# A change to a kernel

A Trainium2 kernel in raw Bass. Each change is traced through the code before it is run; then its result is given, and at the end why.

## The inputs

The reference program's inputs, by name, type and shape:

~~~text
x: float32 [4, 256, 256]
ctx_512: float32 [4, 256, 64]
mask_SxS2_bk1: bool [256, 256]
mask_BxS2_bf0: bool [4, 256]
L0_attn_wq: float32 [256, 2048]
L0_attn_wk: float32 [256, 512]
L0_attn_wv: float32 [256, 512]
L0_attn_wo: float32 [2048, 256]
L0_xattn_Wq: float32 [64, 64]
L0_xattn_bq: float32 [64]
L0_xattn_Wk: float32 [64, 64]
L0_xattn_bk: float32 [64]
L0_ffn_weight: float32 [256, 256]
L0_ffn_scale: float32 [256]
L0_ffn_expert_masks: float32 [32, 256, 256]
L0_ffn_router_w: float32 [32, 256]
~~~

## The kernel

This version passes the check below. Parts that the changes do not touch are left out, as marked.

~~~python
import concourse.bass as bass
from concourse import mybir
from contextlib import ExitStack
B, S, H = 4, 256, 256
NH, NG, D = 16, 4, 128
HG = NH // NG
CHUNK, NCH, TOPK = 32, 8, 4
E_N = 32
CTX = 64
P = 128
KC = H // P
TT = S // P
NT = B * TT
STEPS = NG * 2
NA = NT - TT
EXTRA = NA - 1
SEGS = EXTRA + E_N
ROW = 264
# ... lines 19 to 24 left out
USES = {0: ["K", "Q", "V0", "V1"], 1: ["Q"], 2: ["K", "Q"], 3: ["Q"],
        4: ["K", "Q"], 5: ["Q"], 6: ["K", "Q"], 7: ["Q"]}
USE0 = {l: sum(len(USES[m]) for m in range(l)) for l in range(9)}
ROPE0 = {l: sum(u in ("K", "Q") for m in range(l) for u in USES[m]) for l in range(9)}
N_USE, N_ROPE, PRE = USE0[8], ROPE0[8], 3
SLICES = ["K", "Q0", "V", "Q1", "O0", "Q2", "Q3", "O1", "O2", "O3"]
LATE_HI = {0: 6, 1: 7, 2: 8, 3: 9}
# ... lines 32 to 43 stand in the diff
    ALU, ACT, AX = mybir.AluOpType, mybir.ActivationFunctionType, mybir.AxisListType
    with ExitStack() as ctx:
        def sb(name, shape, dt=fp32):
            return ctx.enter_context(nc.sbuf_tensor(name, shape, dt))
        def pb(name, shape, dt=fp32):
            return ctx.enter_context(nc.psum_tensor(name, shape, dt))
        def sem(name):
            return ctx.enter_context(nc.semaphore(name))
        experts = sb("experts", [P, E_N, KC, H], fp16)
        exp_flat = experts[:, :, :, :].rearrange("p e k o -> p (e k o)")
        spill = sb("spill", [P, 2048])
        early = sb("early", [P, 3072])
# ... lines 56 to 61 left out
        rows = sb("rows", [P, NT, ROW])
        xscore = sb("xscore", [P, NT, ROW])
        xnrow = sb("xnrow", [P, TT, H])
        xnT_hi = sb("xnT_hi", [P, KC, S], f32r)
        xnT_lo = sb("xnT_lo", [P, KC, S], f32r)
        qs = sb("qs", [P, 2, 2, 2, S])
        qt, swap = qs[:, 0], qs[:, 1]
        kt = sb("kt", [P, 2, S + NCH])
        values = sb("values", [P, TT, NG * D])
        pp = sb("pp", [P, 4, 384])
# ... lines 72 to 74 left out
        tab_sb = sb("tab_sb", [P, 4, S])
        cos_sb, sin_sb, cosq_sb, sinq_sb = (tab_sb[:, i] for i in range(4))
        con_all = sb("con_all", [P, 256 + P])
        con, id_sb = con_all[:, 0:256], con_all[:, 256:256 + P]
        id_bf = sb("id_bf", [P, P], bf16)
        ct_bf = sb("ct_bf", [P, 3, P], bf16)
        cau_bf, tri_bf = ct_bf[:, 0], ct_bf[:, 1:3]
# ... lines 82 to 88 stand in the diff
        last_yT = sb("last_yT", [P, 2, TT, P])
        last_y = sb("last_y", [P, TT, H])
        last_oh = sb("last_oh", [P, TT * E_N], bf16)
        smask_sb = sb("smask_sb", [P, TT, S], u8)
        kmask_sb = sb("kmask_sb", [P, B, S], u8)
# ... lines 94 to 98 left out
        iota_s = ffn_sb[:, KC * (H + E_N):KC * (H + E_N) + S]
        tern = ffn_sb[:, 0:KC * H].rearrange("p (k o) -> p k o", k=KC)
        rw_sb = ffn_sb[:, KC * H:KC * (H + E_N)].rearrange("p (k e) -> p k e", k=KC)
        tern_flat = tern[:, :, :].rearrange("p k o -> p (k o)")
        tern_h = sb("tern_h", [P, KC * H], fp16)
        fs_sb = sb("fs_sb", [P, H])
# ... lines 105 to 111 stand in the diff
        idxx = sb("idxx", [P, TT, 8], u32)
        xqk = setup_in[:, 1024:3072].rearrange("p (a n) -> p a n", a=2)
        oh = xnrow[:, 0, 0:NA * E_N // 2].bitcast(bf16)
# ... lines 115 to 127 stand in the diff
        bound = con[:, 144:151]
        eps2, neg_half2 = con[:, 176:178], con[:, 178:180]
        token = con[:, 160:168]
# ... lines 131 to 145 left out
        exp_q = small[:, 240:240 + NA]
        edge_e = small[:, 248:248 + EXTRA]
        place = small[:, 256:256 + NA]
        tile_f = small[:, 264:264 + E_N]
        rw_sum = small[:, 304:336]
# ... lines 151 to 153 left out
        banks = pb("banks", [P, 8, 512])
        proj = banks[:, 0:2]
        sc = banks[:, 2:6]
        ot = banks[:, 6]
# ... lines 158 to 165 stand in the diff
        normed_rows_ready, xnT_in_bank, xnT_hi_ready, xnT_lo_ready = sem("normed_rows_ready"), sem("xnT_in_bank"), sem("xnT_hi_ready"), sem("xnT_lo_ready")
        proj_filled, proj_read_by_act, proj_read_by_dve = sem("proj_filled"), sem("proj_read_by_act"), sem("proj_read_by_dve")
        sin_part_ready, rotation_done, chunk_sums_ready = sem("sin_part_ready"), sem("rotation_done"), sem("chunk_sums_ready")
        recips_ready = sem("recips_ready")
        scores_ready, row_min_ready, exp_ready, probs_ready = sem("scores_ready"), sem("row_min_ready"), sem("exp_ready"), sem("probs_ready")
        probsT_in_bank, probsT_ready = sem("probsT_in_bank"), sem("probsT_ready")
        product_in_bank, oT_hi_ready, oT_lo_ready, output_added = sem("product_in_bank"), sem("oT_hi_ready"), sem("oT_lo_ready"), sem("output_added")
        dve_softmax, dve_ternary, dve_norm, dve_post = sem("dve_softmax"), sem("dve_ternary"), sem("dve_norm"), sem("dve_post")
        x1_ready, x1_normed, x2_ready, cross_scored = sem("x1_ready"), sem("x1_normed"), sem("x2_ready"), sem("cross_scored")
        cross_max_ready, cross_exp_ready, x2_normed, x2T_in_bank = sem("cross_max_ready"), sem("cross_exp_ready"), sem("x2_normed"), sem("x2T_in_bank")
        x2T_ready = sem("x2T_ready")
        top_found, top_indexed = sem("top_found"), sem("top_indexed")
        logits_in_bank, logits_read, expert_ready, logit_exp_ready = sem("logits_in_bank"), sem("logits_read"), sem("expert_ready"), sem("logit_exp_ready")
        row_facts_ready, unit_ready = sem("row_facts_ready"), sem("unit_ready")
        x_rest_loaded, consts_loaded, tables_loaded, ffn_loaded = sem("x_rest_loaded"), sem("consts_loaded"), sem("tables_loaded"), sem("ffn_loaded")
        causal_loaded = sem("causal_loaded")
        mask_bias_ready, pace = sem("mask_bias_ready"), sem("pace")
        var_eps_ready, var_eps2_ready = sem("var_eps_ready"), sem("var_eps2_ready")
        stats_ready, rstd_ready, stats2_ready, rstd2_ready = sem("stats_ready"), sem("rstd_ready"), sem("stats2_ready"), sem("rstd2_ready")
        key_masks_loaded, experts_ready = sem("key_masks_loaded"), sem("experts_ready")
# ... lines 186 to 193 stand in the diff
        def use(b, l, name):
            return PRE + N_USE * b + USE0[l] + USES[l].index(name)
        def bank(l, name):
            return (PRE + USE0[l] + USES[l].index(name)) % 2
        def rope(b, l, name):
            return PRE + N_ROPE * b + ROPE0[l] + (0 if name == "K" or l % 2 else 1)
# ... lines 200 to 202 left out
        def batches(eng, body):
# ... lines 204 to 206 left out
            body(B - 1, False, True)
        def w(name, part):
            t = w_hi if part == 0 else w_lo
            return t[:, SLICES.index(name), :]
        PARTS = ((0, 0), (0, 1), (1, 0))
        def load_seg(engine, table, a, b, top):
# ... lines 213 to 220 stand in the diff
            copy(dst, src).then_inc(done, 1)
        block = ctx.enter_context(nc.Block())
        def read_back(eng, m):
            eng.dma_start(xscore[:, 2 * m:2 * m + 2, :], scratch[2 * m * P:2 * (m + 1) * P].rearrange("(i p) n -> p i n", p=P)).then_inc(back[m], 16)
        @block.sync
        def _(sp):
# ... lines 227 to 232 left out
            sp.dma_start(rows[:, 0:TT, 0:H], xr[:, 0:TT]).then_inc(x0_loaded, 16)
            load_w(0)
            load_w(1)
            sp.dma_start(tab_sb[:, :, :].rearrange("p a s -> p (a s)"), tables).then_inc(tables_loaded, 16)
            for i in range(2, len(SLICES)):
                load_w(i)
                if i == 3:
                    sp.dma_start(rows[:, TT:NT, 0:H], xr[:, TT:NT]).then_inc(x_rest_loaded, 16)
            sp.wait_ge(tl["scattered"], 16 * NA)
            for m in range(NA // 2):
                read_back(sp, m)
            sp.wait_ge(lb["scattered"], 16 * TT)
            sp.dma_start(xscore[:, NA:NT, :], scratch[NA * P:NT * P].rearrange("(i p) n -> p i n", p=P)).then_inc(lb["back"], 16)
            sp.wait_ge(lb["back"], 16)
        @block.gpsimd
        def _(pool):
            def inverse_std(mv_, rstd_, s_in, n, s_out, s_add):
                pool.wait_ge(s_in, n)
                nc.gpsimd.tensor_tensor(rstd_, mv_[:, :, 1], eps2, ALU.add).then_inc(s_add, 1)
# ... lines 252 to 273 left out
            def load_masks(i):
                pool.wait_ge(w_lo_ready, i + 1)
                pool.dma_start(experts[:, 4 * i:4 * i + 4].rearrange("p e k o -> p (e k o)"),
                               masks[:, 4 * i * KC * H:4 * (i + 1) * KC * H]).then_inc(masks_loaded, 16)
            load_masks(0)
            load_masks(1)
            def body(b, first, last):
                for l in range(STEPS):
# ... lines 282 to 301 left out
                    if last and l == 2:
                        inverse_std(mv2, rstd2, stats2_ready, 2 * (b - 1) + 2, rstd2_ready, var_eps2_ready)
                    if l == 0:
# ... lines 305 to 310 stand in the diff
                    if l == 3 and not last:
                        inverse_std(mv, rstd, stats_ready, b + 2, rstd_ready, var_eps_ready)
                    if not first and l in ((1,) if last else (1, 4)):
# ... lines 314 to 316 left out
            def scatters(i0, i1):
                pool.wait_ge(tl["places"], 1)
                for i in range(i0, i1):
                    nc.gpsimd.indirect_dma_start(scratch, bass.IndirectOffsetOnAxis(slot_u[:, i:i + 1], 0),
# ... lines 321 to 326 stand in the diff
                n_.then_inc(tl["normed"], 1)
            def cross_scores(p):
                pool.wait_ge(x1_normed, p + 1)
                if isinstance(p, int) and p == 0:
                    pool.wait_ge(setup_by_act, 8)
                nc.gpsimd.tensor_tensor(post[:, :, :], post[:, :, :], xscore[:, bass.ds(TT * p, TT), 0:S], ALU.mult).then_inc(cross_scored, 1)
                pool.wait_ge(cross_scored, 2 * p + 1)
                pool.wait_ge(mask_bias_ready, 2 * p + 2)
                nc.gpsimd.tensor_tensor(post[:, :, :], post[:, :, :], bias_x[:, :, :], ALU.add).then_inc(cross_scored, 1)
# ... lines 336 to 341 left out
            for i in range(NA, NT):
                nc.gpsimd.indirect_dma_start(scratch, bass.IndirectOffsetOnAxis(slot_u[:, i:i + 1], 0),
                                             rows[:, i, :], None).then_inc(lb["scattered"], 16)
            pool.wait_ge(tl["tokens"], 1)
            for i in range(NT):
                pool.wait_ge(tl["finished"], i + 1)
                nc.gpsimd.indirect_dma_start(out, bass.IndirectOffsetOnAxis(tok_u[:, i:i + 1], 0),
                                             xscore[:, i, 0:H], None).then_inc(tl["written"], 16)
            pool.wait_ge(tl["written"], 16 * NT)
        @block.scalar
        def _(act):
# ... lines 353 to 355 left out
            def split_hi(i):
                act.wait_ge(weight_loaded[i], 16)
                nc.scalar.activation(w_hi[:, i, :], raw[SLICES[i]], ACT.Copy).then_inc(w_hi_ready, 1)
            def copy_ot(dst, s_):
                nc.scalar.activation(dst, ot[:, :], ACT.Copy).then_inc(s_, 1)
            def halves(i, r, n_, bk, width):
                act.wait_ge(proj_filled, n_ + 1)
                need(act, rotation_done, r - 1)
                src = proj[:, bk, 0:width * S].rearrange("p (h s) -> p h s", h=width)
# ... lines 365 to 387 left out
            def body(b, first, last):
                for l in range(STEPS):
# ... lines 390 to 402 left out
                    if not (first and l == 0):
# ... lines 404 to 406 left out
                        nc.scalar.activation(pT[:, :, :], sc[:, 2 * qq:2 * qq + 2, 0:384], ACT.Copy).then_inc(probsT_ready, 1)
# ... lines 408 to 433 left out
                    if l == 0:
                        for i, name in enumerate(("V0", "V1")):
                            act.wait_ge(proj_filled, use(b, 0, name) + 1)
                            nc.scalar.activation(values[:, i, :], proj[:, bank(0, name), :], ACT.Copy).then_inc(proj_read_by_act, 1)
                    if last and l == AT_LOGITS:
# ... lines 439 to 448 stand in the diff
                    late = isinstance(p, int) and p >= B - 2
                    for t in range(TT):
                        i = nc.scalar.activation(post[:, t, :], post[:, t, :], ACT.Exp, bias=xnm[:, t:t + 1],
                                                 scale=rstd2[:, t:t + 1] if late else 1.0, accum_out=xsum[:, t:t + 1])
                    i.then_inc(cross_exp_ready, 1)
                if l == 6:
                    act.wait_ge(x2T_in_bank, p + 1)
                    nc.scalar.activation(post[:, :, :].rearrange("p k s -> p (k s)"), x2T[:, :], ACT.Copy).then_inc(x2T_ready, 1)
                if l == 7:
                    act.wait_ge(expert_ready, p + 1)
                    for t in range(TT):
                        i = nc.scalar.activation(logit[:, t, :], logit[:, t, :], ACT.Exp, bias=lnm[:, t:t + 1],
                                                 scale=rstd2[:, t:t + 1] if isinstance(p, int) and p == LAST else 1.0, accum_out=lsum[:, t:t + 1])
# ... lines 462 to 469 stand in the diff
            sorted_hi(0)
            act.wait_ge(probsT_in_bank, V)
            act.wait_ge(product_in_bank, V - 1)
            nc.scalar.activation(pT[:, :, :], sc[:, 2:4, 0:384], ACT.Copy).then_inc(probsT_ready, 1)
# ... lines 474 to 480 left out
            act.wait_ge(x2_normed, B)
            nc.scalar.activation(last_rows[:, :, 0, :], last_y[:, :, :], ACT.Copy, scale=XN_UNIT).then_inc(lb["rows_hi"], 1)
            post_act(LAST, 7)
            act.wait_ge(lb["x_in_bank"], 1)
            act.wait_ge(lb["cleared"], 1)
            copy_last_x(lambda to, src: nc.scalar.activation(to, src, ACT.Copy), 0, lb["x_copied"])
        @block.vector
        def _(dve):
            def tt(out_, a, b_, op):
                return nc.vector.tensor_tensor(out_, a, b_, op)
            def carrier():
                dve.sem_inc(pace, 1)
            class Chain:
                def __init__(self, s, per):
                    self.s, self.per, self.base, self.n = s, per, 0, 0
                def at(self, base):
# ... lines 497 to 581 left out
            def softmax_max(v, l):
# ... lines 583 to 585 left out
                dve.wait_ge(scores_ready, v + 1)
# ... lines 587 to 592 left out
                mark = s2[:, :, MARK0:MARK0 + 16]
# ... lines 594 to 598 left out
                for h in range(2):
                    view = s2[:, h, P:384].rearrange("p (n c) -> p n c", c=CHUNK)
                    nc.vector.tensor_tensor_reduce(out=view, in0=view, in1=selb[:, h].unsqueeze(2).to_broadcast([P, NCH, CHUNK]),
                                                       scale=1.0, scalar=3.0e38, op0=ALU.add, op1=ALU.min, accum_out=nm[q][:, 2 + h:3 + h]).then_inc(row_min_ready, 1)
# ... lines 603 to 605 left out
            def ot_lo(v1):
                dve.wait_ge(oT_hi_ready, v1 + 1)
                tt(oT_lo[:, :, :].rearrange("p k s -> p (k s)"), ot[:, :], oT_hi[:, :, :].rearrange("p k s -> p (k s)").bitcast(fp32),
                   ALU.subtract).then_inc(oT_lo_ready, 1)
            def body(b, first, last):
                for l in range(STEPS):
                    v = b * STEPS + l
# ... lines 613 to 629 stand in the diff
                                if name == "K":
                                    g = (l // 2 + 1) % NG
                                    times_cos(use(b, l, name), bank(l, name), 1, kt[:, g % 2:g % 2 + 1, 0:S])
# ... lines 633 to 664 left out
                    if last and l == AT_LOGITS:
                        take_logits(b - 1, proj[:, bank(4, "K"), :])
                        post_dve(b - 1, 7)
                        one_hot()
                    if last and l == AT_TABLES:
                        sort_tables()
# ... lines 671 to 678 stand in the diff
                dve.wait_ge(logit_exp_ready, p + 1)
                nc.vector.tensor_scalar(lsum, lsum, XN_UNIT, None, ALU.mult).then_inc(unit_ready, 1)
                dve.wait_ge(unit_ready, p + 1)
                nc.vector.reciprocal(rows[:, bass.ds(TT * p, TT), 257:258].rearrange("p t a -> p (t a)"), lsum).then_inc(row_facts_ready, 1)
            def centre_logits():
                dve.wait_ge(logits_in_bank, B)
                dve.wait_ge(stats2_ready, 2 * B)
                dve.wait_ge(lb["rw_sum"], 1)
# ... lines 687 to 695 left out
            def post_dve(p, l):
                base = p * POST_N
                r2 = rows[:, bass.ds(TT * p, TT), 0:H]
                if l == 1:
                    dve.wait_ge(output_added, STEPS * (p + 1))
                    tt(r2, r2, y[:, :, :], ALU.add).then_inc(x1_ready, 1)
# ... lines 702 to 704 left out
                if l == 0:
                    if isinstance(p, int) and p == 0 or not isinstance(p, int):
                        dve.wait_ge(key_masks_loaded, 32)
                    tt(bias_x[:, :, :], smask_sb[:, :, :], kmask_sb[:, bass.ds(p, 1), :].to_broadcast([P, TT, S]), ALU.max).then_inc(mask_bias_ready, 1)
# ... lines 709 to 752 left out
                if l == 7:
# ... lines 754 to 766 left out
                    nc.vector.tensor_scalar(rows[:, bass.ds(TT * p, TT), 256:257].rearrange("p t a -> p (t a)"), idxx[:, :, 0],
                                            float(E_N - 1), None, ALU.min).then_inc(expert_ready, 1)
# ... lines 769 to 776 left out
            ends = run3[:, :, NA - 1]
            def one_hot():
# ... lines 779 to 781 left out
                dve.wait_ge(expert_ready, B - 1)
                tt(oh3, rows[:, 0:NA, 256].unsqueeze(2).to_broadcast([P, NA, E_N]), iota_e.unsqueeze(1).to_broadcast([P, NA, E_N]),
                   ALU.is_equal).then_inc(tl["onehot"], 1)
            def sort_places():
                top_weight(B - 2)
                tc.wait()
                dve.wait_ge(tl["counts"], 1)
                n = NA * E_N
                tc(nc.vector.tensor_tensor_scan(run[:, 0:n], ot[:, 0:n], zero_row, 0.0, ALU.add, ALU.add))
                i = tt(place_w[:, 0:n], ot[:, n:2 * n], run[:, 0:n], ALU.add)
                tc.count(i)
                dve.wait_ge(tl["chain"], tc.n)
                dve.sem_inc(tl["ranked"], 1)
# ... lines 795 to 805 stand in the diff
                tc.count(nc.vector.scalar_tensor_tensor(edge_c, ends.unsqueeze(1).to_broadcast([P, EXTRA, E_N]), 0.0,
                                                        bound[:, 0:EXTRA].unsqueeze(2).to_broadcast([P, EXTRA, E_N]), ALU.add, ALU.is_lt))
                tc(nc.vector.scalar_tensor_tensor(tile_c, bound[:, 0:EXTRA].unsqueeze(1).to_broadcast([P, E_N - 1, EXTRA]), 0.0,
# ... lines 809 to 875 stand in the diff
            tt(last_oh.rearrange("p (e i) -> p i e", i=TT), rows[:, NA:NT, 256].unsqueeze(2).to_broadcast([P, TT, E_N]),
               iota_e.unsqueeze(1).to_broadcast([P, TT, E_N]), ALU.is_equal).then_inc(lb["onehot"], 1)
            dve.wait_ge(lb["rows_hi"], 1)
            nc.vector.scalar_tensor_tensor(last_rows[:, :, 1, :], last_y[:, :, :], XN_UNIT, last_rows[:, :, 0, :],
                                           ALU.mult, ALU.subtract).then_inc(lb["rows_lo"], 1)
            dve.wait_ge(lb["counts"], 1)
            lc(nc.vector.tensor_tensor_scan(last_run, ot[:, 0:TT * E_N], zero_row[:, 0:TT * E_N], 0.0, ALU.add, ALU.add))
            dve.wait_ge(lb["counts"], 2)
# ... lines 884 to 886 left out
            for t in range(TT):
                nc.vector.tensor_scalar(perm[:, t, :], iota_s, last_place[:, t:t + 1], None, ALU.is_equal).then_inc(lb["perm"], 1)
# ... lines 889 to 891 left out
            lc.count(nc.vector.tensor_reduce(last_edge, last_low, AX.X, ALU.add))
            lc(nc.vector.scalar_tensor_tensor(last_i[:, 1:E_N], last_ends[:, 0:E_N - 1], 2.0, last_start[:, 1:E_N], ALU.mult, ALU.add))
            nc.vector.tensor_copy(last_i[:, E_N:E_N + 1], last_edge).then_inc(lb["tables"], 1)
            top_weight(LAST)
            dve.wait_ge(row_facts_ready, B)
            nc.vector.tensor_scalar(slot_u[:, NA:NT], last_place, float(NA * P), None, ALU.add).then_inc(lb["slots"], 1)
# ... lines 898 to 917 stand in the diff
            spare = [sc[:, 2, :], sc[:, 3, :], y[:, :, :].rearrange("p t n -> p (t n)"), ot[:, :]]
            def transposes(src, bank_):
                for t in range(TT):
                    for kc in range(KC):
                        i = nc.tensor.transpose(bank_[:, kc * S + t * P:kc * S + (t + 1) * P], src[:, t, kc * P:(kc + 1) * P], id_sb[:, :])
# ... lines 923 to 930 left out
            transposes(xnrow, ot).then_inc(xnT_in_bank, 1)
# ... lines 932 to 1018 left out
            def body(b, first, last):
                for l in range(STEPS):
# ... lines 1021 to 1056 left out
                    if l == 5 and not last:
                        pe.wait_ge(normed_rows_ready, b + 2)
                        pe.wait_ge(proj_read_by_act, use(b, 6, "K") - 1)
                        pe.wait_ge(proj_read_by_dve, dve_seen(use(b, 6, "K"), b, 6, "K"))
                        transposes(xnrow, proj[:, bank(6, "K"), :]).then_inc(xnT_in_bank, 1)
# ... lines 1062 to 1069 left out
                    if last and l == AT_LOGITS:
                        pe.wait_ge(x2_normed, b)
                        pe.wait_ge(proj_read_by_act, use(b, 4, "K") - 1)
                        pe.wait_ge(proj_read_by_dve, dve_seen(use(b, 4, "K"), b, 4, "K"))
                        transposes(post, proj[:, bank(4, "K"), :]).then_inc(x2T_in_bank, 1)
                    if not (first and l == 0):
                        if not first and not last and l == 7:
                            pe.wait_ge(logits_read, b + 1)
                        if last and l == AT_COUNTS:
                            pe.wait_ge(tl["ranked"], 1)
                        if l == 1:
                            pe.wait_ge(proj_read_by_act, use(b, 0, "V1") + 1)
                        weigh(v - 1, ((l - 1) % STEPS) // 2)
                    if last and l == AT_LOGITS:
                        pe.wait_ge(x2T_ready, b)
                        token_logits(proj[:, bank(4, "K"), :])
# ... lines 1086 to 1095 stand in the diff
                    if first and l == 7:
                        pe.wait_ge(w_lo_ready, len(SLICES))
                    if l == 0:
# ... lines 1099 to 1118 left out
            def sort_counts(v):
                n = NA * E_N
                pe.wait_ge(tl["onehot"], 1)
                pe.wait_ge(oT_hi_ready, v)
                pe.wait_ge(oT_lo_ready, v)
                mm(ot[:, 0:n], tri_bf[:, 1], oh, start=True, stop=True)
                mm(ot[:, n:2 * n], tri_bf[:, 0], oh, start=True, stop=True).then_inc(tl["counts"], 1)
            def router_sums():
                pe.wait_ge(lb["ones"], 1)
                pe.wait_ge(proj_read_by_act, PRE + N_USE * LAST + USE0[5])
                pe.wait_ge(proj_read_by_dve, PRE + N_ROPE * LAST + ROPE0[5])
# ... lines 1130 to 1232 stand in the diff
    import numpy as np
    import concourse.bacc as bacc
    from concourse.bass_utils import run_bass_kernel_spmd
# ... lines 1236 to 1280 left out
~~~

## The check

Each version is built for the chip and then run in the instruction-level simulator with its race detector on. The run must end, and the outputs must be finite and agree with the reference within bounds. A version can fail by a data race, a semaphore race, a deadlock, NaN or inf, wrong values, a read of memory that it has not written, or a refusal by the build. The simulator fills memory that was never written with NaN and refuses most reads of bytes that still belong to an earlier tile.

## Change 1, to the kernel above

~~~diff
--- before.py
+++ after.py
@@ -32,12 +32,11 @@
 LATE_LO = {0: 5, 1: 6, 2: 7, 3: 8, 4: 9}
 XN_UNIT = 2048.0
 LAST = B - 1
-RING = 22
+WIDE = 4 * P * NA
 LAST_POST = {0: 0, 1: 1, 2: 4, 3: 7}
 AT_LOGITS, AT_COUNTS, AT_TABLES, AT_COLUMNS = 3, 4, 5, 6
-HALVES = (4, 6)
-STAGED_AT = {"product": 2, "x1": 5, "exp": 9, "std": 13, "logits": 17, "perm": 17}
-MULTIPLIED_AT = {"product": 2, "rows": 9, "logits": 10, "counts": 14, "perm": 16, "starts": 17}
+HALVES = (6, 3)
+TIMES_AT = {"product": 2, "rows": SEGS, "logits": SEGS, "counts": SEGS + 6, "perm": SEGS + 10}
 def program(nc, x, ctxT, smask, kmask, wq, wk, wv, wo, xw, ffw, ffscale, masks, tables, consts, causal, out, scratch):
     fp32, f32r, bf16, fp16 = mybir.dt.float32, mybir.dt.float32r, mybir.dt.bfloat16, mybir.dt.float16
     u32, i32, u8 = mybir.dt.uint32, mybir.dt.int32, mybir.dt.uint8
@@ -82,7 +81,6 @@
         post = sb("post", [P, TT, H])
         bias_x = sb("bias_x", [P, TT, H], bf16)
         zeros_bf = sb("zeros_bf", [P, 512], bf16)
-        expT = sb("expT", [P, NA * P], fp16)
         last_rows = sb("last_rows", [P, TT, 2, H], fp16)
         perm = sb("perm", [P, TT, S], fp16)
         last_x = sb("last_x", [P, KC, 4 * S], fp16)
@@ -105,7 +103,7 @@
         ctx_sb = setup_in[:, 0:1024]
         slot_u = sb("slot_u", [P, NT], u32)
         tok_u = sb("tok_u", [P, NT], u32)
-        seg_i = sb("seg_i", [P, 3, E_N], i32)
+        seg_i = sb("seg_i", [P, 2, E_N], i32)
         last_i = sb("last_i", [P, E_N + 1], i32)
         ct_f = probs[:, 0, :]
         lg8x = sb("lg8x", [P, TT, 8])
@@ -115,13 +113,13 @@
         zero_row = zeros_bf[:, :].bitcast(fp32)[:, 0:NA * E_N]
         work = spill
         run, place_w, expert_w, tile_w = (work[:, i * 256:(i + 1) * 256] for i in range(4))
-        sortedT = qs[:, :, :, :, :].rearrange("p a b c s -> p (a b c s)").bitcast(fp16)[:, 0:4 * NA * P].rearrange("p (x k n) -> p x k n", x=2, k=KC)
-        stage_in = [spill[:, 0:6 * H], tab_sb[:, :, :].rearrange("p a s -> p (a s)"), values[:, :, :].rearrange("p a n -> p (a n)"),
-                    pp[:, :, :].rearrange("p a n -> p (a n)"), kt[:, 0, 0:S], kt[:, 1, 0:S]]
-        stage_x = [part[:, i:i + H].bitcast(fp16).rearrange("p (x k n) -> p x k n", x=2, k=KC) for part in stage_in for i in range(0, part.shape[1], H)]
-        stage_m = early[:, :].bitcast(fp16)[:, 0:SEGS * P].rearrange("p (j n) -> p j n", j=SEGS)
-        weighted = early[:, 0:NT * H].rearrange("p (i n) -> p i n", i=NT)
-        row_pairs = (xnrow, spill[:, NA * H:(NA + 2) * H].rearrange("p (i n) -> p i n", i=2), early[:, 2560:3072].rearrange("p (i n) -> p i n", i=2))
+        scratch_f = qs[:, :, :, :, :].rearrange("p a b c s -> p (a b c s)")
+        sortedT = early[:, :].bitcast(fp16).rearrange("p (k n) -> p k n", k=KC)
+        sorted_tiles = early[:, :].bitcast(fp16).rearrange("p (k t n x) -> p k t n x", k=KC, t=NA, x=2)
+        sorted_yT = [part.rearrange("p (i n) -> p i n", i=NA) for part in (tab_sb[:, :, :].rearrange("p a s -> p (a s)")[:, 0:NA * P],
+                                                                          values[:, :, :].rearrange("p a n -> p (a n)")[:, 0:NA * P])]
+        weighted = spill[:, 0:NT * H].rearrange("p (i n) -> p i n", i=NT)
+        row_pairs = (xnrow, spill[:, NA * H:(NA + 2) * H].rearrange("p (i n) -> p i n", i=2), scratch_f[:, 0:512].rearrange("p (i n) -> p i n", i=2))
         cand = con[:, 0:7]
         ncand = con[:, 8:15]
         iota_e = con[:, 72:104]
@@ -158,8 +156,10 @@
         y_flat = banks[:, 7]
         y = y_flat.rearrange("p (t n) -> p t n", t=TT)
         sums_flat = banks[:, :, :].rearrange("p b n -> p (b n)")[:, 0:NA * H]
+        wide_flat = banks[:, 0:NA, :].rearrange("p b n -> p (b n)")
         sort_bank = (0, 1, 3)
-        last_bank = (3, 4)
+        last_bank = (6, 7)
+        out_bank = (5, 6)
         x0_loaded, cross_loaded, masks_loaded = sem("x0_loaded"), sem("cross_loaded"), sem("masks_loaded")
         weight_loaded = [sem(f"weight_loaded{i}") for i in range(len(SLICES))]
         w_hi_ready, w_lo_ready = sem("w_hi_ready"), sem("w_lo_ready")
@@ -186,8 +186,8 @@
         setup_by_pe, setup_by_act, setup_by_dve = sem("setup_by_pe"), sem("setup_by_act"), sem("setup_by_dve")
         idle_zeroed = sem("idle_zeroed")
         idle_bf = post[:, :, :].rearrange("p t n -> p (t n)").bitcast(bf16)[:, 0:512]
-        tl = {n: sem("tl_" + n) for n in ("onehot", "counts", "chain", "places", "scattered", "tokens", "row_experts", "ranked", "normed", "transposed",
-                                          "sortedT", "expert_columns", "expT", "zeros", "tables", "segment", "masked", "staged", "sortedT_hi", "scaled", "finished", "written")}
+        tl = {n: sem("tl_" + n) for n in ("onehot", "counts", "chain", "places", "scattered", "tokens", "ranked", "normed", "transposed",
+                                          "sortedT", "zeros", "tables", "half_done", "half_read", "y_in_bank", "cleared", "sortedT_hi", "scaled", "finished", "written")}
         lb = {n: sem("last_" + n) for n in ("rows_hi", "rows_lo", "onehot", "counts", "chain", "places", "perm", "tables", "x_in_bank", "x_copied", "x_added",
                                             "slots", "scattered", "ones", "rw_in_bank", "rw_sum", "centred", "back", "half_done", "yT", "y_in_bank", "cleared")}
         back = [sem(f"tl_back{m}") for m in range(NA // 2)]
@@ -213,8 +213,6 @@
             return nc.values_load_multi_w_load_instructions(
                 seg_i[0:1, table, a:b], engines=[engine], min_val=0, max_val=top,
                 skip_runtime_bounds_check_because="a tile is a count of at most NA - 1 bounds, and an expert ends ahead of a bound below the rows' number")[1]
-        def staged(j):
-            return stage_x[j % RING]
         def copy_last_x(copy, kc, done):
             src = banks[:, last_bank[kc], :].rearrange("p (x t n) -> p t n x", x=2, t=TT)
             dst = last_x[:, kc, :].rearrange("p (t n x) -> p t n x", t=TT, x=2)[:, :, 0:P, :]
@@ -305,6 +303,9 @@
                         pool.wait_ge(masks_loaded, 32 * (b + 1))
                     if first and l == 0:
                         pool.wait_ge(dve_ternary, 4)
+                    if last and l == 6:
+                        pads = early[:, :].rearrange("p (b n) -> p b n", n=2 * P)[:, :, P:2 * P]
+                        nc.gpsimd.memset(pads, 0.0).then_inc(tl["cleared"], 1)
                     for m in ((), (4, 5))[l == 5] if last and l in (4, 5) else (l,):
                         e_ap = experts[:, bass.ds(b * STEPS + m, 1), :, :].rearrange("p a k o -> p (a k o)")
                         nc.gpsimd.tensor_tensor(e_ap, e_ap, tern_h[:, :], ALU.mult).then_inc(experts_ready, 1)
@@ -321,6 +322,8 @@
                                                  rows[:, i, :], None).then_inc(tl["scattered"], 16)
             def normalise_pair(m):
                 pool.wait_ge(back[m], 16)
+                if m == 2:
+                    pool.wait_ge(scores_ready, B * STEPS)
                 for i in (2 * m, 2 * m + 1):
                     n_ = nc.gpsimd.tensor_scalar(row_pairs[m][:, i % 2, :], xscore[:, i, 0:H], xscore[:, i, 260:261],
                                                  xscore[:, i, 259:260], ALU.mult, ALU.add)
@@ -439,10 +442,6 @@
                         post_act(b - 1, 7)
                     if not first and not last and l != 6:
                         post_act(b - 1, l)
-                    if last and l == AT_COLUMNS:
-                        act.wait_ge(tl["expert_columns"], 1)
-                        nc.scalar.activation(expT[:, 0:4 * P], proj[:, 0], ACT.Copy)
-                        nc.scalar.activation(expT[:, 4 * P:NA * P], proj[:, 1, 0:(NA - 4) * P], ACT.Copy).then_inc(tl["expT"], 1)
             def post_act(p, l, x2T=ot):
                 if l == 3:
                     act.wait_ge(cross_max_ready, p + 1)
@@ -462,8 +461,8 @@
                     i.then_inc(logit_exp_ready, 1)
             def sorted_hi(m):
                 act.wait_ge(tl["transposed"], m + 1)
-                nc.scalar.activation(sortedT[:, 0, :, 2 * m * P:2 * (m + 1) * P],
-                                     banks[:, sort_bank[m], :].rearrange("p (k s) -> p k s", k=KC), ACT.Copy,
+                nc.scalar.activation(sorted_tiles[:, :, 2 * m:2 * m + 2, 0:P, 0],
+                                     banks[:, sort_bank[m], :].rearrange("p (k t n) -> p k t n", k=KC, t=2), ACT.Copy,
                                      scale=XN_UNIT).then_inc(tl["sortedT_hi"], 1)
             batches(act, body)
             V = B * STEPS
@@ -613,17 +612,11 @@
                     softmax_max(v, l)
                     if last and l == AT_COUNTS:
                         sort_places()
-                    if last and l == AT_TABLES:
-                        sort_row_experts()
                     if last and l == AT_LOGITS:
                         post_dve(b - 1, 5)
                     if last and l == AT_COLUMNS:
                         dve.wait_ge(lb["rw_in_bank"], 1)
                         nc.vector.tensor_copy(rw_sum, proj[:, 0, 0:E_N]).then_inc(lb["rw_sum"], 1)
-                        dve.wait_ge(tl["tables"], 1)
-                        sorted_at.extend(load_seg(mybir.EngineType.DVE, 1, 0, E_N // 2, (NA - 1) * P))
-                    if last and l == 7:
-                        sorted_at.extend(load_seg(mybir.EngineType.DVE, 1, E_N // 2, E_N, (NA - 1) * P))
                     def cosines():
                         if not (last and l >= 6):
                             for name in USES[l]:
@@ -671,8 +664,6 @@
                         post_dve(LAST, 0)
                     if last and l == AT_COUNTS:
                         nc.vector.memset(ones_f, -1.0).then_inc(lb["ones"], 1)
-                    if last and l == 7:
-                        sorted_masks()
             POST_N = 7
             pc = Chain(dve_post, POST_N)
             def top_weight(p):
@@ -795,11 +786,6 @@
                 tc(tt(place_w[:, 0:n], place_w[:, 0:n], oh, ALU.mult))
                 tc(nc.vector.tensor_reduce(place, place_w[:, 0:n].rearrange("p (e i) -> p i e", i=NA), AX.X, ALU.add))
                 nc.vector.tensor_copy(slot_u[:, 0:NA], place).then_inc(tl["places"], 1)
-            def sort_row_experts():
-                rows_c = expert_w[:, 0:NA * E_N].rearrange("p (i e) -> p i e", i=NA)
-                tc(nc.vector.scalar_tensor_tensor(rows_c, ends.unsqueeze(1).to_broadcast([P, NA, E_N]), 0.0, token[:, 0:NA].unsqueeze(2).to_broadcast([P, NA, E_N]),
-                                                  ALU.add, ALU.is_le))
-                nc.vector.tensor_reduce(exp_q, rows_c, AX.X, ALU.add).then_inc(tl["row_experts"], 1)
             def sort_tables():
                 edge_c = place_w[:, 0:EXTRA * E_N].rearrange("p (i e) -> p i e", i=EXTRA)
                 tile_c = tile_w[:, 0:EXTRA * (E_N - 1)].rearrange("p (e i) -> p e i", i=EXTRA)
@@ -809,67 +795,44 @@
                                                   ends[:, 0:E_N - 1].unsqueeze(2).to_broadcast([P, E_N - 1, EXTRA]), ALU.add, ALU.is_le))
                 tc.count(nc.vector.tensor_reduce(edge_e, edge_c, AX.X, ALU.add))
                 tc(nc.vector.tensor_reduce(tile_f[:, 1:E_N], tile_c, AX.X, ALU.add))
-                nc.vector.tensor_scalar(seg_i[:, 0, :], tile_f, float(H), None, ALU.mult)
-                nc.vector.tensor_scalar(seg_i[:, 1, :], tile_f, float(P), None, ALU.mult)
-                nc.vector.tensor_copy(seg_i[:, 2, 0:EXTRA], edge_e).then_inc(tl["tables"], 1)
-            sorted_at = []
-            def sorted_masks():
-                dve.wait_ge(tl["expT"], 1)
-                for j in range(SEGS):
-                    e = j - EXTRA
-                    src = expT[:, (j + 1) * P:(j + 2) * P] if e < 0 else expT[:, bass.ds(sorted_at[e], P)]
-                    which = edge_e[:, j:j + 1] if e < 0 else float(e)
-                    nc.vector.tensor_scalar(stage_m[:, j], src, which, None, ALU.is_equal).then_inc(tl["masked"], 1)
+                tc(nc.vector.scalar_tensor_tensor(tile_f[:, 1:E_N], tile_f[:, 1:E_N], float(P), ends[:, 0:E_N - 1], ALU.mult, ALU.add))
+                nc.vector.tensor_scalar(seg_i[:, 0, :], tile_f, 2.0, None, ALU.mult)
+                nc.vector.tensor_copy(seg_i[:, 1, 0:EXTRA], edge_e).then_inc(tl["tables"], 1)
             def sorted_lo(m):
                 dve.wait_ge(tl["sortedT_hi"], m + 1)
-                nc.vector.scalar_tensor_tensor(sortedT[:, 1, :, 2 * m * P:2 * (m + 1) * P],
-                                               banks[:, sort_bank[m], :].rearrange("p (k s) -> p k s", k=KC), XN_UNIT,
-                                               sortedT[:, 0, :, 2 * m * P:2 * (m + 1) * P],
-                                               ALU.mult, ALU.subtract).then_inc(tl["sortedT"], 1)
+                for t in range(2):
+                    i = nc.vector.scalar_tensor_tensor(sorted_tiles[:, :, 2 * m + t, 0:P, 1],
+                                                       banks[:, sort_bank[m], :].rearrange("p (k t n) -> p k t n", k=KC, t=2)[:, :, t, :], XN_UNIT,
+                                                       sorted_tiles[:, :, 2 * m + t, 0:P, 0], ALU.mult, ALU.subtract)
+                i.then_inc(tl["sortedT"], 1)
             batches(dve, body)
             V = B * STEPS
-            def stage(j):
-                if j == 0:
-                    dve.wait_ge(tl["masked"], SEGS)
-                if j <= EXTRA:
-                    dve.wait_ge(tl["sortedT"], (j + 1) // 2 + 1 if j < EXTRA else NA // 2)
-                if j >= RING:
-                    dve.wait_ge(tl["segment"], j - RING + 1)
-                e = j - EXTRA
-                src = sortedT[:, :, :, (j + 1) * P:(j + 2) * P] if e < 0 else sortedT[:, :, :, bass.ds(sorted_at[e], P)]
-                tt(staged(j).rearrange("p x k n -> p (x k) n"), src.rearrange("p x k n -> p (x k) n"),
-                   stage_m[:, j].unsqueeze(1).to_broadcast([P, 2 * KC, P]), ALU.mult).then_inc(tl["staged"], 1)
+            def sorted_sums(o):
+                dve.wait_ge(tl["half_done"], o + 1)
+                for i in range(NA):
+                    r = nc.vector.tensor_reduce(sorted_yT[o][:, i, :], banks[:, i, :].rearrange("p (n x) -> p n x", x=2)[:, 0:P, :], AX.X, ALU.add)
+                r.then_inc(tl["half_read"], 1)
+            def last_sum(o, t):
+                half = banks[:, HALVES[o] + t, :].rearrange("p (n x) -> p n x", x=2)
+                nc.vector.tensor_reduce(last_yT[:, o, t, :], half[:, 0:P, :], AX.X, ALU.add).then_inc(lb["yT"], 1)
             def finish(i, total):
-                if i == 0:
-                    dve.wait_ge(tl["segment"], SEGS)
                 nc.vector.scalar_tensor_tensor(weighted[:, i, :], total, xscore[:, i, 257:258],
                                                fs_sb[:, :], ALU.mult, ALU.mult).then_inc(tl["scaled"], 1)
                 dve.wait_ge(tl["scaled"], i + 1)
                 tt(xscore[:, i, 0:H], weighted[:, i, :], xscore[:, i, 0:H], ALU.add).then_inc(tl["finished"], 1)
             lc = Chain(lb["chain"], 0)
-            last_run, last_rank, last_low = early[:, 2384:2448], early[:, 2448:2512], early[:, 2512:2544]
+            last_run, last_rank, last_low = scratch_f[:, 512:576], scratch_f[:, 576:640], scratch_f[:, 640:672]
             last_ends = last_run.rearrange("p (e i) -> p e i", e=E_N)[:, :, TT - 1]
-            done = [0]
-            def stages(upto):
-                while done[0] < upto:
-                    stage(done[0])
-                    done[0] += 1
-            sorted_lo(0)
-            stages(1)
-            sorted_lo(1)
-            stages(STAGED_AT["product"])
+            for m in range(NA // 2):
+                sorted_lo(m)
             ot_lo(V - 1)
-            sorted_lo(2)
-            stages(STAGED_AT["x1"])
             post_dve(LAST, 1)
             post_dve(LAST, 2)
             post_dve(LAST, 3)
-            stages(STAGED_AT["exp"])
             post_dve(LAST, 4)
             second_stats(LAST)
-            stages(STAGED_AT["std"])
+            sorted_sums(0)
             post_dve(LAST, 5)
-            stages(STAGED_AT["logits"])
             centre_logits()
             post_dve(LAST, 7)
             dve.wait_ge(expert_ready, B)
@@ -898,20 +861,21 @@
             dve.wait_ge(lb["x_in_bank"], 2)
             dve.wait_ge(lb["cleared"], 1)
             copy_last_x(nc.vector.tensor_copy, 1, lb["x_added"])
-            stages(SEGS)
+            sorted_sums(1)
             dve.wait_ge(lb["back"], 16)
             nc.vector.tensor_copy(tok_u[:, :], xscore[:, :, 258]).then_inc(tl["tokens"], 1)
+            dve.wait_ge(lb["half_done"], 1)
+            for t in range(TT):
+                last_sum(0, t)
             for i in range(NA):
+                dve.wait_ge(tl["y_in_bank"], i // 2 + 1)
                 finish(i, sums_flat[:, i * H:(i + 1) * H])
             dve.wait_ge(lb["half_done"], 2)
-            for s_ in range(TT):
-                for o in range(2):
-                    half = banks[:, HALVES[o] + s_, :].rearrange("p (n x) -> p n x", x=2)
-                    i = nc.vector.tensor_reduce(last_yT[:, o, s_, :], half[:, 0:P, :], AX.X, ALU.add)
-                i.then_inc(lb["yT"], 1)
+            for t in range(TT):
+                last_sum(1, t)
             for t in range(TT):
                 dve.wait_ge(lb["y_in_bank"], t + 1)
-                finish(NA + t, banks[:, last_bank[t], 0:H])
+                finish(NA + t, banks[:, out_bank[t], 0:H])
         @block.tensor
         def _(pe):
             mm = nc.tensor.matmul
@@ -1086,10 +1050,9 @@
                     if last and l == AT_TABLES:
                         router_sums()
                     if last and l == AT_COLUMNS:
-                        sort_columns()
                         pe.wait_ge(tl["tables"], 1)
-                        out_at.extend(load_seg(mybir.EngineType.PE, 0, 0, E_N, (NA - 1) * H))
-                        extra_e.extend(load_seg(mybir.EngineType.PE, 2, 0, EXTRA, E_N - 1))
+                        sorted_at.extend(load_seg(mybir.EngineType.PE, 0, 0, E_N, WIDE - 2 * P))
+                        edge_at.extend(load_seg(mybir.EngineType.PE, 1, 0, EXTRA, E_N - 1))
                     if last and l == 7:
                         for m in range(NA // 2):
                             transpose_sorted(m)
@@ -1130,103 +1093,108 @@
                 for kc in range(KC):
                     i = mm(proj[:, 0, 0:E_N], ones_f, rw_sb[:, kc, :], start=(kc == 0), stop=(kc == KC - 1))
                 i.then_inc(lb["rw_in_bank"], 1)
-            def sort_columns():
-                pe.wait_ge(tl["row_experts"], 1)
-                pe.wait_ge(lb["rw_sum"], 1)
-                pe.wait_ge(proj_read_by_act, PRE + N_USE * LAST + USE0[6])
-                pe.wait_ge(proj_read_by_dve, PRE + N_ROPE * LAST + ROPE0[6])
-                for i in range(NA):
-                    e_ = mm(proj[:, i // 4, (i % 4) * P:(i % 4 + 1) * P], exp_q[:, i:i + 1].to_broadcast([P, P]), id_sb[:, :], start=True, stop=True)
-                e_.then_inc(tl["expert_columns"], 1)
             def transpose_sorted(m):
                 pe.wait_ge(tl["normed"], m + 1)
                 if m == 0:
-                    pe.wait_ge(tl["expT"], 1)
+                    pe.wait_ge(lb["rw_sum"], 1)
+                    pe.wait_ge(proj_read_by_act, PRE + N_USE * LAST + USE0[6])
+                    pe.wait_ge(proj_read_by_dve, PRE + N_ROPE * LAST + ROPE0[6])
                 for i in (2 * m, 2 * m + 1):
                     for kc in range(KC):
                         t_ = nc.tensor.transpose(banks[:, sort_bank[m], (kc * 2 + i % 2) * P:(kc * 2 + i % 2 + 1) * P],
                                                  row_pairs[m][:, i % 2, kc * P:(kc + 1) * P], id_sb[:, :])
                 t_.then_inc(tl["transposed"], 1)
-            out_at, extra_e = [], []
+            sorted_at, edge_at = [], []
             batches(pe, body)
             V = B * STEPS
             transpose_probs(V - 1, 1)
             output(V - 2, 6)
             weigh(V - 1, NG - 1)
-            pe.wait_ge(tl["zeros"], 1)
-            pe.wait_ge(tl["sortedT"], 2)
-            for m in range(3):
-                mm(banks[:, m, :], id_bf[:, :], zeros_bf[:, :], start=True, stop=False, skip_group_check=True)
+            pe.wait_ge(tl["sortedT"], NA // 2)
+            pe.wait_ge(tl["cleared"], 1)
             pe.wait_ge(experts_ready, E_N)
-            def multiply(j):
-                pe.wait_ge(tl["staged"], j + 1)
-                e = j - EXTRA
-                for part in range(2):
-                    for kc in range(KC):
-                        i = mm(sums_flat[:, (j + 1) * H:(j + 2) * H] if e < 0 else sums_flat[:, bass.ds(out_at[e], H)], staged(j)[:, part, kc, :],
-                               experts[:, bass.ds(extra_e[j], 1), kc, :].rearrange("p a n -> p (a n)") if e < 0 else experts[:, e, kc, :],
-                               start=False, stop=False, skip_group_check=True)
-                i.then_inc(tl["segment"], 1)
+            def window(flat, at):
+                return flat[:, at:at + 2 * P] if isinstance(at, int) else flat[:, bass.ds(at, 2 * P)]
+            def part_of(expert, kc, o):
+                if isinstance(expert, int):
+                    return experts[:, expert, kc, o * P:(o + 1) * P]
+                return experts[:, bass.ds(expert, 1), kc, o * P:(o + 1) * P].rearrange("p a n -> p (a n)")
+            def times(to, x_of, expert, at, o):
+                for kc in range(KC):
+                    i = mm(window(to, at), part_of(expert, kc, o), window(x_of[:, kc, :], at), start=(kc == 0), stop=(kc == KC - 1), skip_group_check=True)
+                return i
+            def sorted_times(n):
+                o, j = divmod(n, SEGS)
+                if n == SEGS:
+                    pe.wait_ge(tl["half_read"], 1)
+                    edge_at[:] = load_seg(mybir.EngineType.PE, 1, 0, EXTRA, E_N - 1)
+                if o == 1 and j >= EXTRA and (j - EXTRA) % 16 == 0:
+                    e = j - EXTRA
+                    sorted_at[e:e + 16] = load_seg(mybir.EngineType.PE, 0, e, e + 16, WIDE - 2 * P)
+                if j < EXTRA:
+                    i = times(wide_flat, sortedT, edge_at[j], 4 * P * (j + 1), o)
+                else:
+                    i = times(wide_flat, sortedT, j - EXTRA, sorted_at[j - EXTRA], o)
+                if j == SEGS - 1:
+                    i.then_inc(tl["half_done"], 1)
             done = [0]
-            def multiplies(upto):
-                while done[0] < min(upto, SEGS):
-                    multiply(done[0])
+            def until(n):
+                while done[0] < n:
+                    sorted_times(done[0])
                     done[0] += 1
-            multiplies(MULTIPLIED_AT["product"])
+            until(TIMES_AT["product"])
             output(V - 1, 7)
-            multiplies(MULTIPLIED_AT["rows"])
+            until(TIMES_AT["rows"])
             pe.wait_ge(x2_ready, B)
             pe.wait_ge(oT_hi_ready, V)
             pe.wait_ge(oT_lo_ready, V)
             transposes(rows[:, NA:NT, :], ot).then_inc(x2T_in_bank, 1)
-            multiplies(MULTIPLIED_AT["logits"])
+            until(TIMES_AT["logits"])
             pe.wait_ge(x2T_ready, B)
             pe.wait_ge(x1_ready, B)
             token_logits(y_flat)
-            multiplies(MULTIPLIED_AT["counts"])
+            until(TIMES_AT["counts"])
             pe.wait_ge(lb["onehot"], 1)
             pe.wait_ge(logits_read, B + 1)
             mm(ot[:, 0:TT * E_N], tri_bf[:, 1], last_oh[:, :], start=True, stop=True).then_inc(lb["counts"], 1)
             mm(y_flat[:, 0:TT * E_N], tri_bf[:, 0], last_oh[:, :], start=True, stop=True).then_inc(lb["counts"], 1)
-            multiplies(MULTIPLIED_AT["perm"])
+            until(TIMES_AT["perm"])
             pe.wait_ge(lb["perm"], TT)
             pe.wait_ge(lb["rows_lo"], 1)
-            pe.wait_ge(tl["sortedT"], NA // 2)
             for kc in range(KC):
                 for part in range(2):
                     for t in range(TT):
                         i = mm(banks[:, last_bank[kc], part * S:(part + 1) * S], last_rows[:, t, part, kc * P:(kc + 1) * P], perm[:, t, :],
                                start=(t == 0), stop=(t == TT - 1))
                 i.then_inc(lb["x_in_bank"], 1)
-            pe.wait_ge(lb["tables"], 1)
+            until(2 * SEGS)
             def load_last(a, b, top):
                 return nc.values_load_multi_w_load_instructions(
                     last_i[0:1, a:b], engines=[mybir.EngineType.PE], min_val=0, max_val=top,
                     skip_runtime_bounds_check_because="a start is below the rows' number, and an expert ends ahead of a bound below it")[1]
+            pe.wait_ge(lb["tables"], 1)
             edge = load_last(E_N, E_N + 1, E_N - 1)[0]
-            starts = load_last(0, 16, 6 * P)
-            multiplies(MULTIPLIED_AT["starts"])
             pe.wait_ge(lb["x_copied"], 1)
             pe.wait_ge(lb["x_added"], 1)
-            def last_segment(at, weights, mark):
+            for o in range(2):
+                last_flat = banks[:, HALVES[o]:HALVES[o] + TT, :].rearrange("p b n -> p (b n)")
+                if o == 1:
+                    pe.wait_ge(tl["half_read"], 2)
+                    for i in range(NA):
+                        for a in range(2):
+                            t_ = nc.tensor.transpose(banks[:, i // 2, (i % 2) * H + a * P:(i % 2) * H + (a + 1) * P], sorted_yT[a][:, i, :], id_sb[:, :])
+                        if i % 2 == 1:
+                            t_.then_inc(tl["y_in_bank"], 1)
+                times(last_flat, last_x, edge, 4 * P, o)
+                for e in range(E_N):
+                    if e % 16 == 0:
+                        starts = load_last(e, e + 16, 6 * P)
+                    i = times(last_flat, last_x, e, starts[e % 16], o)
+                i.then_inc(lb["half_done"], 1)
+            for t in range(TT):
+                pe.wait_ge(lb["yT"], TT + t + 1)
                 for o in range(2):
-                    to = banks[:, HALVES[o]:HALVES[o] + 2, :].rearrange("p b n -> p (b n)")
-                    for kc in range(KC):
-                        i = mm(window(to, at), weights(kc, o), window(last_x[:, kc, :], at), start=(kc == 0), stop=(kc == KC - 1), skip_group_check=True)
-                    if mark:
-                        i.then_inc(lb["half_done"], 1)
-            def window(flat, at):
-                return flat[:, at:at + 2 * P] if isinstance(at, int) else flat[:, bass.ds(at, 2 * P)]
-            last_segment(4 * P, lambda kc, o: experts[:, bass.ds(edge, 1), kc, o * P:(o + 1) * P].rearrange("p a n -> p (a n)"), False)
-            for e in range(E_N):
-                if e == 16:
-                    starts = load_last(e, e + 16, 6 * P)
-                last_segment(starts[e % 16], lambda kc, o: experts[:, e, kc, o * P:(o + 1) * P], e == E_N - 1)
-                multiplies(done[0] + (2 if e < 12 else 1))
-            for s_ in range(TT):
-                pe.wait_ge(lb["yT"], s_ + 1)
-                for o in range(2):
-                    i = nc.tensor.transpose(banks[:, last_bank[s_], o * P:(o + 1) * P], last_yT[:, o, s_, :], id_sb[:, :])
+                    i = nc.tensor.transpose(banks[:, out_bank[t], o * P:(o + 1) * P], last_yT[:, o, t, :], id_sb[:, :])
                 i.then_inc(lb["y_in_bank"], 1)
 def kernel(x, ctx_512, mask_SxS2_bk1, mask_BxS2_bf0, L0_attn_wq, L0_attn_wk, L0_attn_wv, L0_attn_wo, L0_xattn_Wq,
            L0_xattn_bq, L0_xattn_Wk, L0_xattn_bk, L0_ffn_weight, L0_ffn_scale, L0_ffn_expert_masks, L0_ffn_router_w):
~~~

### Trace

1. The hunks in order.
   - Constants: `RING`, `STAGED_AT`, `MULTIPLIED_AT` go; `WIDE`, `TIMES_AT`, new `HALVES`.
   - `expT` goes; `seg_i` shrinks to two tables.
   - Views: `sortedT` moves from `qs` to `early`; `sorted_yT` lies over `tab_sb` and `values`; `weighted` over `spill`; `row_pairs[2]` and `last_run` over `qs`.
   - Banks: `wide_flat` is 0-5, `last_bank` (6,7), `out_bank` (5,6).
   - Semaphores: the row-expert, expert-columns, expT, masked, staged and segment ones go; `half_done`, `half_read`, `y_in_bank`, `cleared` arrive.
   - Pool: a memset of pads, and a wait on `scores_ready`.
   - ACT: the expT copy goes, and `sorted_hi` is restrided.
   - DVE: masks and staging go; `sorted_sums` and `last_sum` arrive.
   - PE: `sort_columns` goes; `sorted_times` and a new tail arrive.

2. Sizes. NA = 6, EXTRA = 5, SEGS = 37, WIDE = 4·128·6 = 3072. `early` holds 3072 fp32, or 6144 fp16 = 2 × 3072, so `sortedT` fits exactly. `sorted_tiles` gives n = 3072/(6·2) = 256. A tile is 512 columns: 128 hi/lo pairs, then 256 pad columns. `pads` is 12 blocks of 256 fp32, taking 128 to 255, which is fp16 256 to 511. Data and pads together cover every byte.

3. Are window starts right? A row r in tile t lies at 512t + 2(r-128t) = 2(128t + r). The new line computes `tile_f * P + ends`, then seg_i multiplies by 2.0. Expert 0 needs `tile_f[:,0]` = 0; its writer is not printed, and the old table also took that column. An empty last expert with ends = 768 has t = 5 and start 2816 = `WIDE - 2 * P`, ending at 3072. With ends = 128, `is_le` gives t = 1 and start 512. A window never crosses a bank: within a tile the start offset is at most 256 and the width is 256.

4. Does each output column receive the right expert? For j = 0, `edge_at[0]` writes 512..767; for j = 4, 2560..2815. Experts 0..31 then overwrite from their starts to beyond the tile's rows, so the last writer of a row is its owner. An edge expert that ends exactly on the bound is overwritten by the next expert's start. Each window uses `start=(kc == 0)`. The Trainium skill's page on PSUM says that this clears bits of the whole bank but not data; kc = 1 then adds only on columns that kc = 0 has just written. Tile 0 is filled from expert 0 at 0. The columns that DVE sums, `[:, 0:P, :]`, are all written.

5. Is the chain in `sort_tables` intact? The `edge_e` reduce is counted, the `tile_f` reduce goes through `tc(...)`, and the in-place multiply-add is another `tc(...)` ahead of the seg_i copies. Values stay below 2^24. The removed `sort_row_experts` only read `ends`, whose producer was waited for in `sort_places`. Nothing printed still reads `exp_q`.

6. Does Pool's new wait `scores_ready, B * STEPS` deadlock? PE at l == 7 waits `normed` 3 in `transpose_sorted(2)`, so the scores of step 31 must precede it on PE; that line is left out. DVE's `softmax_max` shows one increment per step. Formerly ACT wrote `sortedT` into `qs` after `transposed`. Likely scores come first, and the wait protects `scratch_f[:, 0:512]`. `last_run`, `last_rank` and `last_low` at 512..671 are written by DVE after it has itself waited for score 32. No cycle here.

7. Is `early` free at Pool's memset in l == 6? Its earlier contents are in left-out lines. The old version overwrote it at l == 7 and Pool wrote its top after `back`. The printed evidence points to set-up data; Pool has passed `w_lo_ready` waits in `load_masks`. No printed reader remains in the last batch. PE waits `cleared` ahead of the first window, so no pad is unwritten.

8. Restrided splits. `sorted_hi` writes [P,2,2,128] from a bank filled at `(kc*2 + i%2)*P`, which is k, t, n order. `sorted_lo` uses [P,2,128] operands, three-dimensional, with one PSUM input; legal for VectorE. Its hi input is ordered by `sortedT_hi`. In `transpose_sorted`, the waits on `rw_sum` and the two proj reads are carried over from the removed `sort_columns`, so banks 0 and 1 are free.

9. Start of the tail. PE waits `sortedT` 3, so banks 0, 1 and 3 are read. Banks 4 and 5 were read into `pT`, on which `weigh` depends. DVE now runs `sorted_lo(2)` ahead of `ot_lo(V - 1)`. Could `sorted_hi(2)` need `ot_lo`? ACT's copy of ot needs `product_in_bank`, which PE's `weigh` gives before its `sortedT` wait; formerly `sorted_lo(2)` also preceded `post_dve(LAST, 1)`. No printed cycle.

10. First half. PE runs n = 0, 1, `output`, then n = 2..36; n = 36 raises `half_done` to 1. Banks 6 and 7 stay with ot and y. DVE reaches `sorted_sums(0)` after `second_stats`, reads banks 0-5 into `tab_sb`, whose rotary readers are behind the finished scores. At n = 37 PE waits `half_read` 1; before that it has issued `token_logits`, and `centre_logits` follows `sorted_sums(0)` on DVE. No circular wait.

11. Registers. At n = 37 five edges reload, at j = 5 and j = 21 sixteen starts each: e = 0 and 16. The earlier 37 were live in the old version too, longer. seg_i is not rewritten.

12. Last batch. PE writes banks 6, 7 after `perm` 2, which follows the counts' use. ACT copies bank 6, DVE bank 7. PE runs to n = 73, giving `half_done` 2, then waits `x_copied` and `x_added`. DVE does `sorted_sums(1)` into `values`, which PE's in-order matmuls have finished reading. For o = 0 PE writes 6, 7 while DVE reads 0-5: distinct banks.

13. For o = 1 PE waits `half_read` 2, transposes into banks 0, 1, 2 with an increment per bank, then writes 3, 4. DVE meanwhile sums 6, 7, then finishes bank i//2 after `y_in_bank` i//2 + 1. `lb["half_done"]` is raised once per o, and 2 gates `last_sum(1, t)`. `yT` reaches 4; PE waits 3, then 4. At 3, bank 5 is long read and DVE may read bank 4; at 4, bank 6 was read by `last_sum(0, 0)`. Each wait names one possible set of increments.

14. `weighted` is 8·256 = 2048 in `spill`, an exact fit; `row_pairs[1]` there was transposed long before. `xscore` rows are ordered through back, normed, transposed and sortedT_hi. `zeros_bf` is no longer read by PE, so dropping `zeros` loses nothing.

15. The riskiest access is the reuse of `early` and `qs`, closed for `qs` by `scores_ready` 32 and for the pads by `cleared`; the old contents of `early` are unseen. Banks, counts and windows all agree. The forecast is that the version passes.

Verdict before the run: it passes the check (chance of passing: 81 in 100).

### Result

The version passed the check. It also gave the right result on a Trainium2 chip.

## Why change 1 passed

A near version read memory that it had not written, or went out of bounds:

~~~text
RuntimeError: Attempt to read data for sbuf tensor early (id: 8) accessed memory that's partially uninitialized
~~~

From that version to this one:

~~~diff
--- before.py
+++ after.py
@@ -188,5 +188,5 @@
         idle_bf = post[:, :, :].rearrange("p t n -> p (t n)").bitcast(bf16)[:, 0:512]
         tl = {n: sem("tl_" + n) for n in ("onehot", "counts", "chain", "places", "scattered", "tokens", "ranked", "normed", "transposed",
-                                          "sortedT", "zeros", "tables", "half_done", "half_read", "y_in_bank", "sortedT_hi", "scaled", "finished", "written")}
+                                          "sortedT", "zeros", "tables", "half_done", "half_read", "y_in_bank", "cleared", "sortedT_hi", "scaled", "finished", "written")}
         lb = {n: sem("last_" + n) for n in ("rows_hi", "rows_lo", "onehot", "counts", "chain", "places", "perm", "tables", "x_in_bank", "x_copied", "x_added",
                                             "slots", "scattered", "ones", "rw_in_bank", "rw_sum", "centred", "back", "half_done", "yT", "y_in_bank", "cleared")}
@@ -304,4 +304,7 @@
                     if first and l == 0:
                         pool.wait_ge(dve_ternary, 4)
+                    if last and l == 6:
+                        pads = early[:, :].rearrange("p (b n) -> p b n", n=2 * P)[:, :, P:2 * P]
+                        nc.gpsimd.memset(pads, 0.0).then_inc(tl["cleared"], 1)
                     for m in ((), (4, 5))[l == 5] if last and l in (4, 5) else (l,):
                         e_ap = experts[:, bass.ds(b * STEPS + m, 1), :, :].rearrange("p a k o -> p (a k o)")
@@ -1109,4 +1112,5 @@
             weigh(V - 1, NG - 1)
             pe.wait_ge(tl["sortedT"], NA // 2)
+            pe.wait_ge(tl["cleared"], 1)
             pe.wait_ge(experts_ready, E_N)
             def window(flat, at):
@@ -1124,4 +1128,8 @@
                 if n == SEGS:
                     pe.wait_ge(tl["half_read"], 1)
+                    edge_at[:] = load_seg(mybir.EngineType.PE, 1, 0, EXTRA, E_N - 1)
+                if o == 1 and j >= EXTRA and (j - EXTRA) % 16 == 0:
+                    e = j - EXTRA
+                    sorted_at[e:e + 16] = load_seg(mybir.EngineType.PE, 0, e, e + 16, WIDE - 2 * P)
                 if j < EXTRA:
                     i = times(wide_flat, sortedT, edge_at[j], 4 * P * (j + 1), o)
~~~

The easiest place to break was the half of each tile in `early` that the hi and lo splits do not write. In `sortedT` a tile is 512 fp16 columns. `sorted_hi` and `sorted_lo` fill only `0:P` with `x=2`, columns 0 to 255. `window` reads 256 columns from any even start, so a start of 2 reads columns 2 to 257, and an empty last expert's start of 2816 reads 2816 to 3071, which is all pad.

`nc.gpsimd.memset(pads, 0.0).then_inc(tl["cleared"], 1)` writes columns 256 to 511 of all 12 blocks, and `pe.wait_ge(tl["cleared"], 1)` holds PE ahead of its first window. With the wait on `sortedT`, every byte of `early` that a window can reach is written.

The near version lacked the semaphore, memset and wait, and its message names `early` as "partially uninitialized". It also lacked the reloads of `edge_at` and `sorted_at`, but those lines read `seg_i` and write no byte of `early`, so the memset and its wait are what answer the message. It names no instruction; likely the reader was a window matmul. The rule comes from the check and the message: no read of unwritten memory.

The pads cannot alter a result: the window is the moving operand, so a pad column feeds only its own output column, and both sums take `[:, 0:P, :]`, columns 0 to 255 of each bank. The near version on the chip: not run.

The trace in hindsight. The forecast was right. Steps 2 and 7 decided it: data and pads "cover every byte", and PE waits on `cleared` before the first window. The near version's message ties to that wait and its memset.

One loose phrase, step 14: "dropping `zeros` loses nothing". Its conclusion holds, but the name "zeros" still stands in `tl`; what went is `pe.wait_ge(tl["zeros"], 1)` and PE's three seeding matmuls.

Steps 6, 7, 9 and 10 rested in part on left-out lines: where the last scores are issued, the old contents of `early`, the inside of `weigh`, and the readers of `tab_sb`. The pass shows that no fault arose there in the simulator, and the chip run gave the right result.

To carry over. When tiles are padded so that a fixed-width window may overrun the data, find who writes the pad and which wait puts that write before the first window, even if the pad's products are never read.
